# Causal attention, retention and mixture-of-experts feed-forward layers on a token batch

A Trainium2 kernel in raw Bass, and a series of changes to it. Each change is traced through the code, then its result is given.

The kernel runs stages in sequence, and PE, ACT, Pool and DVE pass a `phase` barrier between them. In the attention stage PE turns `qs` and `ks` through `QB` and `KB`, computes scores per head into `SB`, ACT exponentiates them into `probs`, Pool applies the causal mask and PE averages with `Vs` into `AVB`, after which DVE divides by the row sums and adds the projected result to `x`. The retention stage walks the tiles of each batch row, with masked scores inside a tile and a running `state` across tiles that DVE updates from `bank[5]`. The feed-forward stage evaluates all experts with router gates, three units deep through `MID` and `HTB`. Counting semaphores, attached to the producing instructions and waited on with computed targets, order the engines.

## The inputs

The reference program's inputs, by name, type and shape:

~~~text
L0_attn_a_x: float32 [4, 512, 128]
L0_attn_a_W_q: float32 [64, 128]
L0_attn_a_W_k: float32 [64, 128]
L0_attn_a_W_v: float32 [1024, 128]
L0_attn_a_W_nudge: float32 [16, 4, 4]
L0_attn_a_chamber_bonus: float32 [16, 16]
L0_attn_a_W_out: float32 [128, 1024]
L0_attn_a_simple_roots: float32 [4, 4]
L0_attn_b_Wq: float32 [128, 128]
L0_attn_b_Wk: float32 [128, 128]
L0_attn_b_Wv: float32 [128, 128]
L0_attn_b_Wo: float32 [128, 128]
L0_attn_b_gn_w: float32 [128]
L0_attn_b_gn_b: float32 [128]
L0_ffn_router_DE: float32 [128, 8]
L0_ffn_w_in_shared_FD: float32 [256, 128]
L0_ffn_w_out_shared_DF: float32 [128, 256]
L0_ffn_w_swiglu_FD: float32 [256, 128]
L0_ffn_w_in_eDF: float32 [8, 128, 256]
L0_ffn_w_swiglu_eDF: float32 [8, 128, 256]
L0_ffn_w_out_eFD: float32 [8, 256, 128]
~~~

## The kernel

This version passes the check below. Parts that the changes do not touch are left out, as marked.

~~~python
import numpy as np
import concourse.bass as bass
from concourse import mybir
from contextlib import ExitStack
def hybrid_block_kernel(nc: bass.Bass, x_in: bass.AP, w_qk: bass.AP, w_qk_rows: bass.AP, fold: bass.AP,
                        w_v: bass.AP, bonus: bass.AP, w_out: bass.AP, ret_qkv: bass.AP, ret_o: bass.AP,
                        gn: bass.AP, router: bass.AP, ffn_in: bass.AP, ffn_out: bass.AP,
                        consts: bass.AP, out: bass.AP, stages: str = "frf"):
    F32 = mybir.dt.float32
    BF16 = mybir.dt.bfloat16
    I32 = mybir.dt.int32
    ALU = mybir.AluOpType
    ACT = mybir.ActivationFunctionType
    AX = mybir.AxisListType
    P = 128
    B, T, D = x_in.shape
    TT = T // P
    NT = B * TT
    H = 16
    HG = 4
    NG = H // HG
    STEPS = B * NG
    J = TT * H
    DK = 4
    DV = w_v.shape[1] // H
    VW = DV + 1
    SLOT = 32
    E = router.shape[1]
    U = E + 1
    FF = ffn_in.shape[1] // (2 * U)
    RD = D // H
    EPS = 1e-5
    NORM2 = 1e-24
    LOW = -3.0e38
    PB = 4
    SPAN = 10 * P
    ctx = ExitStack()
    with ctx:
        def sb(name, shape, dt=F32):
            return ctx.enter_context(nc.sbuf_tensor(name, shape, dt))
        def sem(name):
            return ctx.enter_context(nc.semaphore(name))
# ... lines 43 to 72 left out
        V = big[:, :].rearrange("p (b g t r w) -> p b g t r w", b=B, g=NG, t=TT, r=HG)
# ... lines 74 to 84 left out
        def take(n):
            taken[0] += n
            assert taken[0] <= PB * SPAN
            return room[:, taken[0] - n:taken[0]]
# ... lines 89 to 112 left out
        bank = [ctx.enter_context(nc.psum_tensor(f"bank{i}", [P, 512], F32)) for i in range(8)]
# ... lines 114 to 120 left out
        S = {n: sem(n) for n in names.split()}
        block = ctx.enter_context(nc.Block())
        def barrier(eng, n):
            eng.drain().then_inc(S["phase"], 1)
            eng.wait_ge(S["phase"], 4 * n)
        FINAL = 4 * (2 + 2 * stages.count('f') + stages.count('r'))
        QB, KB, AVB, SB = bank[6], bank[7], bank[4:6], bank[0:4]
        BLK = [0, 512, 1024, 896]
        CHUNKS = [((0, 0),), ((1, 0), (3, 384)), ((2, 0),)]
        WIDTH = [512, 512, 256]
        ve = nc.vector
        def rsqrt(v, y, t):
            ve.tensor_scalar(y.bitcast(I32), v.bitcast(I32), 1, None, ALU.logical_shift_right)
            ve.drain()
            ve.tensor_scalar(y.bitcast(I32), y.bitcast(I32), -1.0, float(0x5f3759df), ALU.mult, ALU.add)
            ve.drain()
            for _ in range(3):
                ve.tensor_tensor(t, y, y, ALU.mult)
                ve.drain()
                ve.scalar_tensor_tensor(t, t, -0.5, v, ALU.mult, ALU.mult)
                ve.drain()
                ve.scalar_tensor_tensor(y, t, 1.5, y, ALU.add, ALU.mult)
                ve.drain()
# ... lines 144 to 158 left out
        def _(sp):
# ... lines 160 to 162 left out
            for dst, src in early:
                sp.dma_start(dst, src).then_inc(S["loads"], 16)
            late = ((wo[:], w_out), (wr[:], router), (wff[:], ffn_in), (wfo[:], ffn_out),
                    (rqkv[:], ret_qkv), (rwo[:], ret_o), (gnw[:], gn))
            for dst, src in late:
                sp.dma_start(dst, src).then_inc(S["loads_late"], 16)
            sp.wait_ge(S["phase"], FINAL)
            sp.dma_start(out.rearrange("b (t p) d -> p (b t) d", p=P), x[:]).then_inc(S["stored"], 16)
# ... lines 171 to 207 left out
        def proj_act(act):
            se = nc.scalar
            act.wait_ge(S["fold_ready"], 1)
            se.activation(wproj[:, 128:256], bank[0][:, 0:128], ACT.Copy).then_inc(S["proj_ready"], 1)
            act.sem_inc(S["qk_out"], 1)
            act.sem_inc(S["v_out"], 2)
            with act.Fori(0, B) as b:
                act.wait_ge(S["xn_turned"], b + 2)
                se.activation(xnT[:, :], bank[0][:, :], ACT.Copy).then_inc(S["xnT_ready"], 1)
                act.wait_ge(S["qk_done"], b + 1)
                act.wait_ge(S["qk_used"], b + 1)
                for half in range(2):
                    src = bank[1 + half][:, :].rearrange("p (t k g c) -> p t (k g) c", t=2, k=4, g=NG)
                    dst = qk.rearrange("p k (g t r) d -> p t (k g) (r d)", g=NG, t=TT)
                    dsq = sq.rearrange("p (k g t c) -> p t (k g) c", k=3, g=NG, t=TT)
                    for t in range(2):
                        se.activation(dsq[:, 2 * half + t], src[:, t, 0:3 * NG], ACT.Square)
                        last = se.activation(dst[:, 2 * half + t], src[:, t], ACT.Copy)
                last.then_inc(S["qk_out"], 1)
                for n in range(2 * TT):
                    act.wait_ge(S["v_done"], b * 2 * TT + n + 1)
                    for g in range(2):
                        last = se.activation(V[:, b, 2 * (n % 2) + g, n // 2, :, 0:DV],
                                             bank[3 + n % 2][:, g * 256:(g + 1) * 256]
                                             .rearrange("p (r w) -> p r w", r=HG), ACT.Copy)
                    last.then_inc(S["v_out"], 1)
                act.wait_ge(S["dots_ready"], b + 1)
                se.activation(sig.rearrange("p j d -> p (j d)"), dots, ACT.Tanh, scale=1.5)\
                    .then_inc(S["tanh_ready"], 1)
        def proj_pool(pool):
            ge = nc.gpsimd
            with pool.Fori(0, B) as b:
                pool.wait_ge(S["sig_ready"], b + 1)
                ge.tensor_tensor(lvl[:, :, :], bdf[:, :, :], sig[:, :, 3:4].to_broadcast([P, J, 8]), ALU.mult)
                pool.drain()
                ge.tensor_tensor(lvl[:, :, :], lvl[:, :, :], blo[:, :, :], ALU.add)
                for r, n in ((2, 4), (1, 2), (0, 1)):
# ... lines 245 to 249 left out
                    pool.drain()
                    dst = lvl[:, :, 0:n] if n > 1 else bon.rearrange("p (j c) -> p j c", c=1)
                    ge.tensor_tensor(dst, lvl[:, :, 0:n], dif[:, :, 0:n], ALU.add)
                pool.drain()
# ... lines 254 to 256 left out
        def split(v, parts):
            n = v.shape[1]
            ve.tensor_copy(parts[:, 0, :], v)
            ve.drain()
            ve.tensor_tensor(res[:, 0:n], v, parts[:, 0, :], ALU.subtract)
            ve.drain()
            ve.tensor_copy(parts[:, 1, :], res[:, 0:n])
            ve.drain()
            ve.tensor_tensor(res[:, 0:n], res[:, 0:n], parts[:, 1, :], ALU.subtract)
            ve.drain()
            ve.tensor_copy(parts[:, 2, :], res[:, 0:n])
            ve.drain()
        def place(dst, b, slots, src, width):
            d = dst[:, bass.ds(b * NG, NG), :].rearrange("p g (q s) -> p (g q) s", s=SLOT)
            for s in slots:
                ve.tensor_copy(d[:, :, s:s + width], src.rearrange("p (j w) -> p j w", w=width))
        def proj_dve(dve):
            dve.wait_ge(S["loads"], 7 * 16)
            ve.tensor_copy(identb[:, :], ident).then_inc(S["consts_ready"], 1)
            for s in (qs, ks):
                ve.memset(s[:, :, :].rearrange("p s n -> p (s n)"), 0.0)
            ve.memset(Vs[:, :, :, :, DV:VW].rearrange("p s t r w -> p (s t r) w"), 1.0)
# ... lines 279 to 284 left out
            ve.drain()
            ve.memset(qs[:, :, :].rearrange("p s (q n) -> p (s q) n", n=SLOT)[:, :, 24:27], 1.0)
            ve.memset(ks[:, :, :].rearrange("p s (q n) -> p (s q) n", n=SLOT)[:, :, 27:30], 1.0)
            dve.sem_inc(S["qk_used"], 1)
            with dve.Fori(0, B) as b:
                dve.wait_ge(S["xn_turned"], b + 1)
                layernorm(b, lambda t: xn[:, t, :]).then_inc(S["xn_ready"], 1)
                dve.wait_ge(S["qk_out"], b + 2)
                ve.tensor_reduce(n2, sq.rearrange("p (j d) -> p j d", d=DK), AX.X, ALU.add)
                ve.drain()
                ve.tensor_scalar(nv[:, :], n2[:, 0:2 * J], NORM2, None, ALU.max)
                ve.drain()
                rsqrt(nv[:, :], rqk, nt[:, :])
                rq, rk = rqk[:, 0:J], rqk[:, J:2 * J]
                def wide(v):
                    return v.rearrange("p (j d) -> p j d", d=1).to_broadcast([P, J, DK])
                def by4(v):
                    return v.rearrange("p (j d) -> p j d", d=DK)
# ... lines 303 to 307 left out
                ve.drain()
                ve.tensor_scalar(nv[:, 0:J], nv[:, 0:J], NORM2, None, ALU.max)
                ve.drain()
                rsqrt(nv[:, 0:J], ru, nt[:, 0:J])
# ... lines 312 to 317 left out
                split(qv, part)
                place(qs, b, (0, 4, 8), part[:, 0, :], DK)
                place(qs, b, (12, 16), part[:, 1, :], DK)
                place(qs, b, (20,), part[:, 2, :], DK)
                ve.drain()
                split(kv, part)
                place(ks, b, (0, 12, 20), part[:, 0, :], DK)
                place(ks, b, (4, 16), part[:, 1, :], DK)
                place(ks, b, (8,), part[:, 2, :], DK)
                ve.drain()
                dve.wait_ge(S["bonus_turned"], b + 1)
                split(bon, mpart)
                for i in range(3):
                    place(ks, b, (24 + i,), mpart[:, i, :], 1)
                ve.tensor_copy(bT[0:H, :], bank[5][0:H, :])
                ve.drain()
                ve.tensor_tensor_scan(mT[0:H, :], bT[0:H, :], bT[0:H, :], LOW, ALU.max, ALU.max)\
                    .then_inc(S["max_ready"], 1)
                dve.wait_ge(S["max_turned"], b + 1)
                ve.tensor_scalar(mneg.rearrange("p (g t r) -> p t g r", g=NG, t=TT),
                                 bank[6][:, 0:J].rearrange("p (t g r) -> p t g r", t=TT, g=NG),
                                 -1.0, None, ALU.mult)
                ve.drain()
                split(mneg, mpart)
                for i in range(3):
                    place(qs, b, (27 + i,), mpart[:, i, :], 1)
                ve.drain()
        def turn(pe, te, s):
            pe.wait_ge(S["added"], s)
            for b_, src in ((QB, qs), (KB, ks)):
                for t in range(TT):
                    last = te.matmul(b_[:, t * P:(t + 1) * P], src[:, s, t * P:(t + 1) * P], identb[:, :],
                                     start=True, stop=True)
                last.then_inc(S["turned"], 1)
        def scores(pe, te, s, g):
            row = slice(SLOT * g, SLOT * (g + 1))
            for c in range(3):
                pe.wait_ge(S["expd"], 12 * s + 3 * g + c + 1)
                for k, off in CHUNKS[c]:
                    last = te.matmul(SB[(3 * g + c) % 4][:, off:off + T - k * P], kt[row, k * P:(k + 1) * P],
                                     qt[row, k * P:T], start=True, stop=True)
                last.then_inc(S["scored"], 1)
        def average(pe, te, s, g):
            pe.wait_ge(S["masked"], HG * s + g + 1)
            pe.wait_ge(S["normed"], HG * s + g + 1)
            for q in range(TT):
                for k in range(q + 1):
                    at = BLK[k] + (q - k) * P
                    last = te.matmul(AVB[g % 2][:, q * VW:(q + 1) * VW], probs[:, g, at:at + P],
                                     Vs[:, s, k, g, :], start=(k == 0), stop=(k == q))
            last.then_inc(S["averaged"], 1)
        def turn_out(pe, te, s):
            pe.wait_ge(S["normed"], HG * s + HG + 2)
            for c in range(2):
                for t in range(TT):
                    last = te.transpose((QB, KB)[c][:, t * P:(t + 1) * P], o[:, t, c * P:(c + 1) * P], ident)
                last.then_inc(S["o_turned"], 1)
        def project(pe, te, s):
            pe.wait_ge(S["o_copied"], 2 * s + 2)
            for t in range(TT):
                for c in range(2):
                    last = te.matmul(KB[:, t * P:(t + 1) * P], ot[:, c, t * P:(t + 1) * P],
                                     wo[:, (s % NG) * 2 + c, :], start=(c == 0), stop=(c == 1))
            last.then_inc(S["outed"], 1)
        def attn_pe(pe):
            te = nc.tensor
            pe.wait_ge(S["loads_late"], 7 * 16)
            def step(s, first=False, final=False):
                scores(pe, te, s, 1)
                average(pe, te, s, 0)
                if not first:
                    turn_out(pe, te, s - 1)
                scores(pe, te, s, 2)
                average(pe, te, s, 1)
                if not first:
                    project(pe, te, s - 1)
                scores(pe, te, s, 3)
                if not final:
                    turn(pe, te, s + 1)
                average(pe, te, s, 2)
                if not final:
                    pe.wait_ge(S["operands"], 2 * s + 4)
                    scores(pe, te, s + 1, 0)
                average(pe, te, s, 3)
            turn(pe, te, 0) if False else None
            for b_, src in ((QB, qs), (KB, ks)):
                for t in range(TT):
                    last = te.matmul(b_[:, t * P:(t + 1) * P], src[:, 0, t * P:(t + 1) * P], identb[:, :],
                                     start=True, stop=True)
                last.then_inc(S["turned"], 1)
            pe.wait_ge(S["operands"], 2)
            scores(pe, te, 0, 0)
            step(0, first=True)
            with pe.Fori(1, STEPS - 1) as s:
                step(s)
            step(STEPS - 1, final=True)
            turn_out(pe, te, STEPS - 1)
            project(pe, te, STEPS - 1)
        def attn_act(act):
            se = nc.scalar
            act.sem_inc(S["expd"], 4)
            def operands(s):
                act.wait_ge(S["turned"], 2 * s + 1)
                se.activation(qt[:, :], QB[:, :], ACT.Copy).then_inc(S["operands"], 1)
                act.wait_ge(S["turned"], 2 * s + 2)
                se.activation(kt[:, :], KB[:, :], ACT.Copy).then_inc(S["operands"], 1)
            def exps(s, g, reuse=True):
                if reuse:
                    act.wait_ge(S["averaged"], HG * s + g - PB + 1)
                for c in range(3):
                    act.wait_ge(S["scored"], 12 * s + 3 * g + c + 1)
                    se.activation(probs[:, g, 512 * c:512 * c + WIDTH[c]], SB[(3 * g + c) % 4][:, 0:WIDTH[c]],
                                  ACT.Exp).then_inc(S["expd"], 1)
            def outputs(s):
                for c in range(2):
                    act.wait_ge(S["o_turned"], 2 * s + c + 1)
                    se.activation(ot[:, c, :], (QB, KB)[c][:, :], ACT.Copy).then_inc(S["o_copied"], 1)
            def step(s, first=False, final=False):
                exps(s, 1, not first)
                if not first:
                    outputs(s - 1)
                exps(s, 2, not first)
                exps(s, 3, not first)
                if not final:
                    operands(s + 1)
                    exps(s + 1, 0)
            operands(0)
            exps(0, 0, False)
            step(0, first=True)
            with act.Fori(1, STEPS - 1) as s:
                step(s)
            step(STEPS - 1, final=True)
            outputs(STEPS - 1)
        def attn_pool(pool):
            ge = nc.gpsimd
            def mask(s, g):
                for c, at, n in ((0, BLK[0], 1), (1, BLK[1], 2), (2, BLK[2], 1)):
                    pool.wait_ge(S["expd"], 12 * s + 3 * g + c + 5)
                    pool.sem_inc(S["seen"], 1)
                    blk = probs[:, g, at:at + P] if n == 1 else \
                        bass.AP(probs[:, g, at:at + P].tensor, probs[:, g, at:at + P].offset,
                                [probs[:, g, at:at + P].ap[0], [BLK[3] - BLK[1], 2], [1, P]])
                    last = ge.affine_select(out=blk, in_=blk, compare_op=ALU.is_ge, fill=0.0, base=0,
                                            pattern=[[0, n], [1, P]] if n > 1 else [[1, P]],
                                            channel_multiplier=-1)
                last.then_inc(S["masked"], 1)
            with pool.Fori(0, STEPS) as s:
                for g in range(HG):
                    mask(s, g)
        def attn_dve(dve):
            dve.sem_inc(S["normed"], 2)
            dve.sem_inc(S["added"], 1)
            def norm(s, g):
                dve.wait_ge(S["averaged"], HG * s + g + 1)
                sums = AVB[g % 2][:, 0:TT * VW].rearrange("p (t w) -> p t w", w=VW)
                ve.reciprocal(rec[:, :], sums[:, :, DV])
                ve.drain()
                ve.tensor_tensor(o[:, :, g * DV:(g + 1) * DV], sums[:, :, 0:DV],
                                 rec[:, :].rearrange("p (t w) -> p t w", w=1).to_broadcast([P, TT, DV]),
                                 ALU.mult).then_inc(S["normed"], 1)
                ve.drain()
            def add(s):
                dve.wait_ge(S["outed"], s + 1)
                xs_ = x[:, bass.ds((s // NG) * TT, TT), :]
                ve.tensor_tensor(xs_, xs_, KB[:, :].rearrange("p (t d) -> p t d", t=TT), ALU.add)\
                    .then_inc(S["added"], 1)
                ve.drain()
            def step(s, first=False):
                if not first:
                    dve.wait_ge(S["o_turned"], 2 * s)
                norm(s, 0)
                norm(s, 1)
                if not first:
                    add(s - 1)
                norm(s, 2)
                norm(s, 3)
            step(0, first=True)
            with dve.Fori(1, STEPS) as s:
                step(s)
            add(STEPS - 1)
        late = [0]
        def room2(n):
            late[0] += n
            assert late[0] <= STEPS * TT * HG * VW
            return big[:, late[0] - n:late[0]]
        xall = room2(NT * D).rearrange("p (t d) -> p t d", t=NT)
        ghalf = room2(NT * U).rearrange("p (t u) -> p t u", t=NT)
        gsq = room2(NT * U).rearrange("p (t u) -> p t u", t=NT)
        sc = room2(TT * E).rearrange("p (t e) -> p t e", t=TT)
        pair1 = room2(TT * E * E).rearrange("p (t e j) -> p t e j", t=TT, e=E)
        pair2 = room2(TT * E * E).rearrange("p (t e j) -> p t e j", t=TT, e=E)
        rank = room2(TT * E).rearrange("p (t e) -> p t e", t=TT)
        gate = room2(TT * E).rearrange("p (t e) -> p t e", t=TT)
        xstat = room2(D)
        xT = room2(P)
        hT = room2(3 * 2 * P).rearrange("p (n c) -> p n c", n=3)
        hid = room2(3 * 2 * P).rearrange("p (n c) -> p n c", n=3)
        tan = room2(3 * 2 * P).rearrange("p (n c) -> p n c", n=3)
        MID, HTB, OUTB, XTB = bank[0:3], bank[3:6], bank[6], bank[7]
        NU = U * NT
        def route_dve(dve, f):
            with dve.Fori(0, B) as b:
                dve.wait_ge(S["x_turned"], f * B + b + 1)
                layernorm(b, lambda t: xn[:, t, :]).then_inc(S["x_static"], 1)
# ... lines 522 to 539 left out
                ve.drain()
                ve.tensor_scalar(rank[:, :, :], rank[:, :, :], 2.0, None, ALU.is_lt)
                dve.wait_ge(S["tanh_ready"], B + f * B + b + 1)
                ve.tensor_scalar(gate[:, :, :], gate[:, :, :], 0.25, 0.25, ALU.mult, ALU.add)
# ... lines 544 to 551 left out
        def route_pe(pe, f):
            te = nc.tensor
            if f == 0:
                pe.sem_inc(S["x_turned"], 1)
            with pe.Fori(0, B) as b:
                pe.wait_ge(S["x_static"], f * B + b + 1)
                for t in range(TT):
# ... lines 559 to 562 left out
                for t in range(TT):
                    last = te.matmul(bank[2][:, t * E:(t + 1) * E], xnT[:, t * P:(t + 1) * P], wr[:, :],
                                     start=True, stop=True)
                last.then_inc(S["f_scored"], 1)
        def route_act(act, f):
            se = nc.scalar
            with act.Fori(0, B) as b:
                act.wait_ge(S["x_turned"], f * B + b + 2)
                se.activation(xnT[:, :], bank[0][:, :], ACT.Copy).then_inc(S["x_copied"], 1)
                act.wait_ge(S["sc_ready"], f * B + b + 1)
                se.activation(gate[:, :, :], sc[:, :, :], ACT.Tanh, scale=0.5).then_inc(S["tanh_ready"], 1)
        def moe_pe(pe, f):
            te = nc.tensor
            base = f * NU
            def turn_x(t):
                pe.wait_ge(S["m_static"], f * NT + t + 1)
                te.transpose(XTB[:, 0:P], xstat, ident).then_inc(S["m_turned"], 1)
            def mid(t, u):
                if u == 0:
                    pe.wait_ge(S["m_copied"], f * NT + t + 1)
                pe.wait_ge(S["hidden"], base + U * t + u + 1)
                te.matmul(MID[u % 3][:, :], xT, wff[:, u, :], start=True, stop=True).then_inc(S["mids"], 1)
            def turn_h(t, u):
                pe.wait_ge(S["hidden"], base + U * t + u + 4)
                pe.wait_ge(S["h_copied"], base + U * t + u + 1)
                for c in range(2):
                    last = te.transpose(HTB[u % 3][:, c * P:(c + 1) * P], hid[:, u % 3, c * P:(c + 1) * P], ident)
                last.then_inc(S["h_turned"], 1)
            def down(t, u):
                pe.wait_ge(S["h_copied"], base + U * t + u + 4)
                if u == 0:
                    pe.wait_ge(S["f_added"], f * NT + t + 1)
                for c in range(2):
                    last = te.matmul(OUTB[:, 0:D], hT[:, u % 3, c * P:(c + 1) * P], wfo[:, u, c, :],
                                     start=(u == 0 and c == 0), stop=(u == U - 1 and c == 1))
                if u == U - 1:
                    last.then_inc(S["f_out"], 1)
            def tile(t, first=False, final=False):
                for u in range(U):
                    mid(t, u)
                    for k, fn in ((2, turn_h), (3, down)):
                        if u >= k:
                            fn(t, u - k)
                        elif not first:
                            fn(t - 1, U + u - k)
                    if u == 5 and not final:
                        turn_x(t + 1)
            turn_x(0)
            tile(0, first=True)
            with pe.Fori(1, NT - 1) as t:
                tile(t)
            tile(NT - 1, final=True)
            turn_h(NT - 1, U - 2)
            down(NT - 1, U - 3)
# ... lines 617 to 619 left out
        def moe_act(act, f):
            se = nc.scalar
            base = f * NU
            if f == 0:
                act.sem_inc(S["h_copied"], 3)
            def tanh(t, u):
                act.wait_ge(S["mids"], base + U * t + u + 1)
                se.activation(tan[:, u % 3, :], MID[u % 3][:, 0:FF], ACT.Tanh, scale=ghalf[:, t, u:u + 1])\
                    .then_inc(S["tanhs"], 1)
            def copy_h(t, u):
                act.wait_ge(S["h_turned"], base + U * t + u + 1)
                se.activation(hT[:, u % 3, :], HTB[u % 3][:, 0:2 * P], ACT.Copy).then_inc(S["h_copied"], 1)
            def copy_x(t):
                act.wait_ge(S["m_turned"], f * NT + t + 1)
                se.activation(xT, XTB[:, 0:P], ACT.Copy).then_inc(S["m_copied"], 1)
            def tile(t, first=False, final=False):
                for u in range(U):
                    tanh(t, u)
                    if u == U - 1 and not final:
                        copy_x(t + 1)
                    if u >= 2:
                        copy_h(t, u - 2)
                    elif not first:
                        copy_h(t - 1, U + u - 2)
# ... lines 644 to 650 left out
        def moe_dve(dve, f):
# ... lines 652 to 655 left out
            def hide(t, u):
                dve.wait_ge(S["tanhs"], base + U * t + u + 1)
                m = MID[u % 3]
                ve.scalar_tensor_tensor(tan[:, u % 3, :], tan[:, u % 3, :], 1.0, m[:, 0:FF], ALU.add, ALU.mult)
                ve.drain()
                ve.scalar_tensor_tensor(hid[:, u % 3, :], tan[:, u % 3, :], gsq[:, t, u:u + 1], m[:, FF:2 * FF],
                                        ALU.mult, ALU.mult).then_inc(S["hidden"], 1)
            def add(t):
                dve.wait_ge(S["f_out"], f * NT + t + 1)
                ve.tensor_tensor(x[:, t, :], x[:, t, :], OUTB[:, 0:D], ALU.add).then_inc(S["f_added"], 1)
            def tile(t, first=False):
                for u in range(U):
                    hide(t, u)
                    if u == 1 and not first:
                        add(t - 1)
            tile(0, first=True)
            with dve.Fori(1, NT) as t:
                tile(t)
            add(NT - 1)
        def moe_pool(pool, f):
            ge = nc.gpsimd
            ge.tensor_copy(xstat, xall[:, 0, :]).then_inc(S["m_static"], 1)
            with pool.Fori(1, NT) as t:
                pool.wait_ge(S["m_turned"], f * NT + t)
                ge.tensor_copy(xstat, xall[:, t, :]).then_inc(S["m_static"], 1)
        late[0] = 0
        qkv = room2(TT * 3 * D).rearrange("p (t c) -> p t c", t=TT)
        qT = room2(T)
        kT = room2(4 * T).rearrange("p (m n) -> p m n", m=4)
# ... lines 685 to 690 left out
        def retain_dve(dve):
            mean, var, mu, avar, dev, rs_, aa, bb = (st[:, i:i + 1] for i in range(8))
            with dve.Fori(0, B) as b:
                layernorm(b, lambda t: xn[:, t, :]).then_inc(S["r_ln"], 1)
                for t in range(TT):
                    dve.wait_ge(S["r_qkv"], b * TT + t + 1)
                    ve.tensor_tensor(qkv[:, t, 0:2 * D], bank[1 + t][:, 0:2 * D], cst[:, 512:768], ALU.mult)\
                        .then_inc(S["r_decayed"], 1)
                for t in range(TT):
# ... lines 700 to 706 left out
                    if t < TT - 1:
                        dve.wait_ge(S["r_kv"], b * (TT - 1) + t + 1)
                        if t == 0:
                            ve.tensor_tensor(state, bank[5][:, 0:D], statemask, ALU.mult).then_inc(S["r_state"], 1)
                        else:
                            ve.tensor_tensor(stmp, bank[5][:, 0:D], statemask, ALU.mult)
                            ve.drain()
                            ve.scalar_tensor_tensor(state, state, decay128, stmp, ALU.mult, ALU.add)\
                                .then_inc(S["r_state"], 1)
                        ve.drain()
                dve.wait_ge(S["r_yT"], b + 1)
# ... lines 718 to 746 left out
        def retain_pe(pe):
            te = nc.tensor
            def score(b, t):
                for m in range(4):
                    for r in range(4):
                        row, tok = slice(32 * r, 32 * r + 32), slice(t * P, (t + 1) * P)
                        last = te.matmul(bank[1 + r][:, m * P:(m + 1) * P], kT[row, m, tok], qT[row, tok],
                                         start=True, stop=True)
                last.then_inc(S["r_scored"], 1)
            with pe.Fori(0, B) as b:
                pe.wait_ge(S["r_ln"], b + 1)
                for t in range(TT):
                    last = te.transpose(bank[0][:, t * P:(t + 1) * P], xn[:, t, :], ident)
                last.then_inc(S["r_turned"], 1)
                pe.wait_ge(S["r_xT"], b + 1)
                for t in range(TT):
                    te.matmul(bank[1 + t][:, 0:3 * D], xnT[:, t * P:(t + 1) * P], rqkv[:, :], start=True, stop=True)\
                        .then_inc(S["r_qkv"], 1)
                for t in range(TT):
                    pe.wait_ge(S["r_decayed"], b * TT + t + 1)
                    te.transpose(bank[5][:, t * P:(t + 1) * P], qkv[:, t, 0:D], ident)
                    last = te.transpose(bank[6][:, t * P:(t + 1) * P], qkv[:, t, D:2 * D], ident)
                last.then_inc(S["r_opT"], 1)
                pe.wait_ge(S["r_op"], b + 1)
                score(b, 0)
                for t in range(TT):
                    pe.wait_ge(S["r_masked"], b * TT + t + 1)
                    if t < TT - 1:
                        score(b, t + 1)
                    if t > 0:
                        pe.wait_ge(S["r_ycopied"], b * TT + t)
                        pe.wait_ge(S["r_state"], b * (TT - 1) + t)
                        te.matmul(bank[7][:, 0:D], qT[:, t * P:(t + 1) * P], state, start=True, stop=False)
                    for h in range(H):
                        last = te.matmul(bank[7][:, h * RD:(h + 1) * RD], sT[:, t % 2, h, :],
                                         qkv[:, t, 2 * D + h * RD:2 * D + (h + 1) * RD],
                                         start=(t == 0 and h == 0), stop=(h == H - 1))
                    last.then_inc(S["r_summed"], 1)
                    if t < TT - 1:
                        te.matmul(bank[5][:, 0:D], qkv[:, t, D:2 * D], qkv[:, t, 2 * D:3 * D], start=True, stop=True)\
                            .then_inc(S["r_kv"], 1)
                pe.wait_ge(S["r_ycopied"], b * TT + TT)
                for t in range(TT):
                    last = te.transpose(bank[0][:, t * P:(t + 1) * P], y[:, t * P:(t + 1) * P], ident)
                last.then_inc(S["r_yT"], 1)
                pe.wait_ge(S["r_stats"], 2 * b + 1)
                te.matmul(bank[6][:, 0:2], groupavg, st[:, 8:10], start=True, stop=True).then_inc(S["r_avg"], 1)
                pe.wait_ge(S["r_stats"], 2 * b + 2)
                te.matmul(bank[6][:, 2:3], groupavg, st[:, 4:5], start=True, stop=True).then_inc(S["r_avg"], 1)
                pe.wait_ge(S["r_z"], b + 1)
                for t in range(TT):
                    last = te.matmul(bank[6][:, t * P:(t + 1) * P], zT[:, t * P:(t + 1) * P], rwo[:, :],
                                     start=True, stop=True)
                last.then_inc(S["r_out"], 1)
                pe.wait_ge(S["r_added"], b + 1)
        def retain_act(act):
            se = nc.scalar
            with act.Fori(0, B) as b:
                act.wait_ge(S["r_turned"], b + 1)
                se.activation(xnT[:, :], bank[0][:, :], ACT.Copy).then_inc(S["r_xT"], 1)
                for t in range(TT):
                    act.wait_ge(S["r_decayed"], b * TT + t + 1)
                    se.activation(qkv[:, t, 2 * D:3 * D], bank[1 + t][:, 2 * D:3 * D], ACT.Copy)
                act.wait_ge(S["r_opT"], b + 1)
                se.activation(qT, bank[5][:, :], ACT.Copy)
                for m in range(4):
                    last = se.activation(kT[:, m, :], bank[6][:, :], ACT.Copy, scale=cst[:, 833 + m:834 + m])
                last.then_inc(S["r_op"], 1)
                for t in range(TT):
                    act.wait_ge(S["r_summed"], b * TT + t + 1)
                    se.activation(y[:, t * P:(t + 1) * P], bank[7][:, 0:D], ACT.Copy).then_inc(S["r_ycopied"], 1)
        @block.tensor
        def _(pe):
# ... lines 820 to 824 left out
            for st in stages:
                if st == "f":
# ... lines 827 to 829 left out
                    n, f = n + 2, f + 1
                else:
                    retain_pe(pe)
                    n += 1
                barrier(pe, n)
        @block.scalar
        def _(act):
# ... lines 837 to 841 left out
            for st in stages:
                if st == "f":
# ... lines 844 to 846 left out
                    n, f = n + 2, f + 1
                else:
                    retain_act(act)
                    n += 1
                barrier(act, n)
        @block.gpsimd
        def _(pool):
# ... lines 854 to 858 left out
            for st in stages:
                if st == "f":
                    barrier(pool, n + 1)
                    moe_pool(pool, f)
                    n, f = n + 2, f + 1
                else:
                    n += 1
                barrier(pool, n)
        @block.vector
        def _(dve):
# ... lines 869 to 873 left out
            for st in stages:
                if st == "f":
# ... lines 876 to 882 left out
                    n, f = n + 2, f + 1
                else:
                    retain_dve(dve)
                    n += 1
                barrier(dve, n)
def host_layout(i):
    H, DK, D, P, E = 16, 4, 128, 128, 8
# ... lines 890 to 903 left out
    a["w_out"] = f("L0_attn_a_W_out").T.reshape(8, P, D).transpose(1, 0, 2)
    a["ret_qkv"] = np.concatenate([f(f"L0_attn_b_W{n}").T for n in "qkv"], 1)
    a["ret_o"] = f("L0_attn_b_Wo").T
    a["gn"] = np.stack([f("L0_attn_b_gn_w"), f("L0_attn_b_gn_b")], 1)
# ... lines 908 to 924 left out
def kernel(**inputs):
    import concourse.bacc as _bacc
    from concourse.bass_utils import run_bass_kernel_spmd as _run
    arrays = host_layout(inputs)
    nc = _bacc.Bacc("TRN2", target_bir_lowering=False, num_devices=1)
    args = [nc.dram_tensor(f"in_{n}", v.shape, mybir.dt.from_np(v.dtype), kind="ExternalInput").ap()
            for n, v in arrays.items()]
    res = nc.dram_tensor("out_0", arrays["x_in"].shape, mybir.dt.float32, kind="ExternalOutput").ap()
    hybrid_block_kernel(nc, *args, res)
    r = _run(nc, [{f"in_{n}": v for n, v in arrays.items()}], core_ids=[0])
    return r.results[0]["out_0"]
~~~

## The check

Each version is built for the chip and then run in the instruction-level simulator with its race detector on. The run must end, and the outputs must be finite and agree with the reference within bounds. A version can fail by a data race (a PSUM bank conflict among them), a semaphore race, a deadlock, NaN or inf, wrong values, a read of memory that it has not written, or a refusal by the build. The simulator fills memory that was never written with NaN and refuses most reads of bytes that still belong to an earlier tile.

## Change 1, to the kernel above

~~~diff
--- before.py
+++ after.py
@@ -770,6 +770,9 @@
                 pe.wait_ge(S["r_op"], b + 1)
                 score(b, 0)
                 for t in range(TT):
+                    if t < TT - 1:
+                        te.matmul(bank[5][:, 0:D], qkv[:, t, D:2 * D], qkv[:, t, 2 * D:3 * D], start=True, stop=True)\
+                            .then_inc(S["r_kv"], 1)
                     pe.wait_ge(S["r_masked"], b * TT + t + 1)
                     if t < TT - 1:
                         score(b, t + 1)
@@ -783,8 +786,7 @@
                                          start=(t == 0 and h == 0), stop=(h == H - 1))
                     last.then_inc(S["r_summed"], 1)
                     if t < TT - 1:
-                        te.matmul(bank[5][:, 0:D], qkv[:, t, D:2 * D], qkv[:, t, 2 * D:3 * D], start=True, stop=True)\
-                            .then_inc(S["r_kv"], 1)
+                        pe.wait_ge(S["r_state"], b * (TT - 1) + t + 1)
                 pe.wait_ge(S["r_ycopied"], b * TT + TT)
                 for t in range(TT):
                     last = te.transpose(bank[0][:, t * P:(t + 1) * P], y[:, t * P:(t + 1) * P], ident)
~~~

In `retain_pe`, the `bank[5]` matmul that increments `r_kv` moves to the top of each `t` iteration, and a wait on `r_state` is added at the iteration's end. Two things are to be checked: whether `bank[5]` has been read by its earlier consumers before each moved matmul writes it, and whether `state` keeps the value of tile `t - 1` until the `bank[7]` matmul of tile `t` has read it.

Before the loop `bank[5]` holds transposes that ACT copies with `se.activation(qT, bank[5][:, :], ACT.Copy)`. Four more activations follow on that FIFO queue, the last raises `r_op`, and PE waits for it ahead of `score(b, 0)`. Between tiles the new wait on `r_state` at `b * (TT - 1) + t + 1` holds PE until the update of tile `t`; that update, or the drained `stmp` product before it, has then read `bank[5]`. This place holds.

`state` is a single buffer, rewritten in place by `ve.scalar_tensor_tensor(state, state, decay128, stmp, ALU.mult, ALU.add)` behind `dve.wait_ge(S["r_kv"], b * (TT - 1) + t + 1)`. Take `b` = 0 and `t` = 1. The moved matmul raises `r_kv` to 2 at the top of the iteration, which satisfies that wait, while the `bank[7]` matmul is still to come.

That matmul waits for `r_state` >= 1, which counts tile 0's write. It is a lower bound, so it neither holds back the tile 1 rewrite nor waits for it. PE's read of `state` and DVE's rewrite are unordered: a data race on `state`.

Verdict: it fails with a data race.

Result: the version failed with a data race.

~~~text
RaceCondition: Single-core race (core 0)
READ(big) without proper synchronization with prior op WRITE(big) which is DVE instruction #1071, but this READ is only synchronized with DVE instructions through #1069.
Prior Instruction I-3339 : DVE TensorScalarPtr out=[dt.float32@big_set+8192:[[16640, 128], [1, 128]]] in=[dt.float32@big_set+8192:[[16640, 128], [1, 128]], dt.float32@cst_set+832:[[837, 128], [1, 1]], dt.float32@big_set+8320:[[16640, 128], [1, 128]]] op0=AluOpType.mult reverse0=False op1=AluOpType.add reverse1=False apply_transpose=False is_tensor_scalar_addr=False is_scalar_tensor_tensor=True is_tensor_tensor_scan=False negate_second_output=False  update:S[r_state]++1
[cut]
~~~

## Change 2, to the kernel above

This one passes the check and is taken as given; a later change starts from it.

~~~diff
--- before.py
+++ after.py
@@ -775,7 +775,6 @@
                         score(b, t + 1)
                     if t > 0:
                         pe.wait_ge(S["r_ycopied"], b * TT + t)
-                        pe.wait_ge(S["r_state"], b * (TT - 1) + t)
                         te.matmul(bank[7][:, 0:D], qT[:, t * P:(t + 1) * P], state, start=True, stop=False)
                     for h in range(H):
                         last = te.matmul(bank[7][:, h * RD:(h + 1) * RD], sT[:, t % 2, h, :],
~~~

## Change 3, to the kernel above

This one passes the check and is taken as given; a later change starts from it.

~~~diff
--- before.py
+++ after.py
@@ -357,10 +357,11 @@
                     last = te.matmul(SB[(3 * g + c) % 4][:, off:off + T - k * P], kt[row, k * P:(k + 1) * P],
                                      qt[row, k * P:T], start=True, stop=True)
                 last.then_inc(S["scored"], 1)
-        def average(pe, te, s, g):
-            pe.wait_ge(S["masked"], HG * s + g + 1)
-            pe.wait_ge(S["normed"], HG * s + g + 1)
-            for q in range(TT):
+        def average(pe, te, s, g, tiles=range(TT)):
+            if 0 in tiles:
+                pe.wait_ge(S["masked"], HG * s + g + 1)
+                pe.wait_ge(S["normed"], HG * s + g + 1)
+            for q in tiles:
                 for k in range(q + 1):
                     at = BLK[k] + (q - k) * P
                     last = te.matmul(AVB[g % 2][:, q * VW:(q + 1) * VW], probs[:, g, at:at + P],
~~~

## Change 4, on top of change 3

~~~diff
--- before.py
+++ after.py
@@ -342,13 +342,11 @@
                 for i in range(3):
                     place(qs, b, (27 + i,), mpart[:, i, :], 1)
                 ve.drain()
-        def turn(pe, te, s):
-            pe.wait_ge(S["added"], s)
-            for b_, src in ((QB, qs), (KB, ks)):
-                for t in range(TT):
-                    last = te.matmul(b_[:, t * P:(t + 1) * P], src[:, s, t * P:(t + 1) * P], identb[:, :],
-                                     start=True, stop=True)
-                last.then_inc(S["turned"], 1)
+        def turn(te, s, to, src):
+            for t in range(TT):
+                last = te.matmul(to[:, t * P:(t + 1) * P], src[:, s, t * P:(t + 1) * P], identb[:, :],
+                                 start=True, stop=True)
+            last.then_inc(S["turned"], 1)
         def scores(pe, te, s, g):
             row = slice(SLOT * g, SLOT * (g + 1))
             for c in range(3):
@@ -366,7 +364,8 @@
                     at = BLK[k] + (q - k) * P
                     last = te.matmul(AVB[g % 2][:, q * VW:(q + 1) * VW], probs[:, g, at:at + P],
                                      Vs[:, s, k, g, :], start=(k == 0), stop=(k == q))
-            last.then_inc(S["averaged"], 1)
+            if TT - 1 in tiles:
+                last.then_inc(S["averaged"], 1)
         def turn_out(pe, te, s):
             pe.wait_ge(S["normed"], HG * s + HG + 2)
             for c in range(2):
@@ -394,18 +393,18 @@
                     project(pe, te, s - 1)
                 scores(pe, te, s, 3)
                 if not final:
-                    turn(pe, te, s + 1)
-                average(pe, te, s, 2)
-                if not final:
+                    turn(te, s + 1, QB, qs)
+                    average(pe, te, s, 2, (0, 1))
+                    pe.wait_ge(S["added"], s + 1)
+                    turn(te, s + 1, KB, ks)
+                    average(pe, te, s, 2, (2, 3))
                     pe.wait_ge(S["operands"], 2 * s + 4)
                     scores(pe, te, s + 1, 0)
+                else:
+                    average(pe, te, s, 2)
                 average(pe, te, s, 3)
-            turn(pe, te, 0) if False else None
-            for b_, src in ((QB, qs), (KB, ks)):
-                for t in range(TT):
-                    last = te.matmul(b_[:, t * P:(t + 1) * P], src[:, 0, t * P:(t + 1) * P], identb[:, :],
-                                     start=True, stop=True)
-                last.then_inc(S["turned"], 1)
+            turn(te, 0, QB, qs)
+            turn(te, 0, KB, ks)
             pe.wait_ge(S["operands"], 2)
             scores(pe, te, 0, 0)
             step(0, first=True)
@@ -417,11 +416,6 @@
         def attn_act(act):
             se = nc.scalar
             act.sem_inc(S["expd"], 4)
-            def operands(s):
-                act.wait_ge(S["turned"], 2 * s + 1)
-                se.activation(qt[:, :], QB[:, :], ACT.Copy).then_inc(S["operands"], 1)
-                act.wait_ge(S["turned"], 2 * s + 2)
-                se.activation(kt[:, :], KB[:, :], ACT.Copy).then_inc(S["operands"], 1)
             def exps(s, g, reuse=True):
                 if reuse:
                     act.wait_ge(S["averaged"], HG * s + g - PB + 1)
@@ -429,26 +423,17 @@
                     act.wait_ge(S["scored"], 12 * s + 3 * g + c + 1)
                     se.activation(probs[:, g, 512 * c:512 * c + WIDTH[c]], SB[(3 * g + c) % 4][:, 0:WIDTH[c]],
                                   ACT.Exp).then_inc(S["expd"], 1)
-            def outputs(s):
-                for c in range(2):
-                    act.wait_ge(S["o_turned"], 2 * s + c + 1)
-                    se.activation(ot[:, c, :], (QB, KB)[c][:, :], ACT.Copy).then_inc(S["o_copied"], 1)
             def step(s, first=False, final=False):
                 exps(s, 1, not first)
-                if not first:
-                    outputs(s - 1)
                 exps(s, 2, not first)
                 exps(s, 3, not first)
                 if not final:
-                    operands(s + 1)
                     exps(s + 1, 0)
-            operands(0)
             exps(0, 0, False)
             step(0, first=True)
             with act.Fori(1, STEPS - 1) as s:
                 step(s)
             step(STEPS - 1, final=True)
-            outputs(STEPS - 1)
         def attn_pool(pool):
             ge = nc.gpsimd
             def mask(s, g):
@@ -468,11 +453,13 @@
         def attn_dve(dve):
             dve.sem_inc(S["normed"], 2)
             dve.sem_inc(S["added"], 1)
-            def norm(s, g):
+            def norm(s, g, first=False):
                 dve.wait_ge(S["averaged"], HG * s + g + 1)
                 sums = AVB[g % 2][:, 0:TT * VW].rearrange("p (t w) -> p t w", w=VW)
                 ve.reciprocal(rec[:, :], sums[:, :, DV])
                 ve.drain()
+                if g == 0 and not first:
+                    dve.wait_ge(S["o_turned"], 2 * s)
                 ve.tensor_tensor(o[:, :, g * DV:(g + 1) * DV], sums[:, :, 0:DV],
                                  rec[:, :].rearrange("p (t w) -> p t w", w=1).to_broadcast([P, TT, DV]),
                                  ALU.mult).then_inc(S["normed"], 1)
@@ -483,18 +470,32 @@
                 ve.tensor_tensor(xs_, xs_, KB[:, :].rearrange("p (t d) -> p t d", t=TT), ALU.add)\
                     .then_inc(S["added"], 1)
                 ve.drain()
-            def step(s, first=False):
+            def operands(s, c):
+                dve.wait_ge(S["turned"], 2 * s + c + 1)
+                ve.tensor_copy((qt, kt)[c][:, :], (QB, KB)[c][:, :]).then_inc(S["operands"], 1)
+            def outputs(s):
+                for c in range(2):
+                    dve.wait_ge(S["o_turned"], 2 * s + c + 1)
+                    ve.tensor_copy(ot[:, c, :], (QB, KB)[c][:, :]).then_inc(S["o_copied"], 1)
+            def step(s, first=False, final=False):
+                norm(s, 0, first)
                 if not first:
-                    dve.wait_ge(S["o_turned"], 2 * s)
-                norm(s, 0)
+                    outputs(s - 1)
                 norm(s, 1)
                 if not first:
                     add(s - 1)
+                if not final:
+                    operands(s + 1, 0)
+                    operands(s + 1, 1)
                 norm(s, 2)
                 norm(s, 3)
+            operands(0, 0)
+            operands(0, 1)
             step(0, first=True)
-            with dve.Fori(1, STEPS) as s:
+            with dve.Fori(1, STEPS - 1) as s:
                 step(s)
+            step(STEPS - 1, final=True)
+            outputs(STEPS - 1)
             add(STEPS - 1)
         late = [0]
         def room2(n):
~~~

The copies of `operands` and `outputs` move from `attn_act` to `attn_dve`, `turn` is split by bank, and `average` for head 2 is issued in halves around the `KB` turn. Two things are to be checked: whether `QB` has been fully read when `turn` writes it without waiting on `added`, and whether the new order of waits in `attn_dve` and `attn_pe` contains no cycle.

On PE, `turn(te, s + 1, QB, qs)` follows `project(pe, te, s - 1)`, which waits for `o_copied` at 2s. Each `outputs` call adds two, so 2s means both transposed halves of `o` for step s - 1 have left `QB` and `KB`. In step 0 PE has already passed `operands` at 2. The `added` wait guards `KB`, which `add` reads, and it still precedes the `KB` turn. `QB` is free. The copies into `qt` and `kt` wait for `turned` from 2s + 3 on, raised behind `scores(pe, te, s, 3)`; the Trainium skill's TensorE page says matmuls complete in program order.

In step s DVE needs `averaged` 4s + 1 and `o_turned` 2s, both issued before `project`; `outputs` then releases `project`. `averaged` 4s + 2 also precedes `project`, and `add` brings `added` to s + 1 before DVE waits on `turned`. The first half of head 2 needs `normed` 4s + 3 = 2 + 4s + 1, met by `norm(s, 0)`. So `turned` reaches 2s + 4, then `operands` does. ACT's `exps` wait only on `scored` and the previous step's `averaged`. No cycle exists.

Verdict: it passes the check.

Result: the version passed the check.

## Change 5, on top of change 2

~~~diff
--- before.py
+++ after.py
@@ -770,6 +770,9 @@
                 pe.wait_ge(S["r_op"], b + 1)
                 score(b, 0)
                 for t in range(TT):
+                    if t < TT - 1:
+                        te.matmul(bank[5][:, 0:D], qkv[:, t, D:2 * D], qkv[:, t, 2 * D:3 * D], start=True, stop=True)\
+                            .then_inc(S["r_kv"], 1)
                     pe.wait_ge(S["r_masked"], b * TT + t + 1)
                     if t < TT - 1:
                         score(b, t + 1)
@@ -782,8 +785,7 @@
                                          start=(t == 0 and h == 0), stop=(h == H - 1))
                     last.then_inc(S["r_summed"], 1)
                     if t < TT - 1:
-                        te.matmul(bank[5][:, 0:D], qkv[:, t, D:2 * D], qkv[:, t, 2 * D:3 * D], start=True, stop=True)\
-                            .then_inc(S["r_kv"], 1)
+                        pe.wait_ge(S["r_state"], b * (TT - 1) + t + 1)
                 pe.wait_ge(S["r_ycopied"], b * TT + TT)
                 for t in range(TT):
                     last = te.transpose(bank[0][:, t * P:(t + 1) * P], y[:, t * P:(t + 1) * P], ident)
~~~

In `retain_pe`, the matmul that increments `r_kv` moves to the top of each `t` iteration, and a wait on `r_state` is placed at the iteration's end. Two things are to be checked: whether `retain_dve` cannot update `state` for tile `t` before the `bank[7]` matmul of tile `t` has read it, and whether each `bank[5]` result is consumed before the next moved matmul overwrites it.

DVE's update of `state` for tile `t` stands behind `dve.wait_ge(S["r_kv"], b * (TT - 1) + t + 1)`, and the matmul that raises this count now opens PE's iteration `t`. The `bank[7]` matmul that reads `state` comes later in that iteration, after the wait on `r_masked`, `score(b, t + 1)` and the wait on `r_ycopied`.

Take `b` = 0 and `t` = 1. The wait at the end of iteration 0 required `r_state` >= 1, so tile 0's write is in place. The opening matmul then lifts `r_kv` to 2, and DVE may form `stmp` and run `ve.scalar_tensor_tensor(state, state, decay128, stmp, ALU.mult, ALU.add)` over the same buffer. PE asks for `r_state` >= 2 only after the read, so the read can meet `state` before, during or after the rewrite: a data race, and a chip could add tile 1's own product as history.

`bank[5]` is safe: that same closing wait means DVE has consumed tile `t`'s product before the next opening matmul, and the first one follows `r_op`. The first place decides.

Verdict: it fails with a data race.

Result: the version failed with a data race.

~~~text
RaceCondition: Single-core race (core 0)
READ(big) without proper synchronization with prior op WRITE(big) which is DVE instruction #1071, but this READ is only synchronized with DVE instructions through #1069.
Prior Instruction I-3336 : DVE TensorScalarPtr out=[dt.float32@big_set+8192:[[16640, 128], [1, 128]]] in=[dt.float32@big_set+8192:[[16640, 128], [1, 128]], dt.float32@cst_set+832:[[837, 128], [1, 1]], dt.float32@big_set+8320:[[16640, 128], [1, 128]]] op0=AluOpType.mult reverse0=False op1=AluOpType.add reverse1=False apply_transpose=False is_tensor_scalar_addr=False is_scalar_tensor_tensor=True is_tensor_tensor_scan=False negate_second_output=False  update:S[r_state]++1
[cut]
~~~
